# A change to a kernel

A Trainium2 kernel in raw Bass for eight cores. Each change is traced through the code before it is run; then its result is given, and at the end why.

## The inputs

From the reference program:

~~~python
kernel_name = 'mk_prb_d1_jaxref_1024_2ffdf8'
def setup_inputs(seed: int = 0):
    np.random.seed(seed)
    _w = jnp.asarray
    def _L0_attn_setup():
        import jax, jax.numpy as jnp
        import numpy as np
        D_MODEL = 1024
        D_STATE = 128
        D_CONV = 4
        EXPAND = 2
        HEADDIM = 64
        D_INNER = EXPAND * D_MODEL
        NHEADS = D_INNER // HEADDIM
        CONV_DIM = D_INNER + 2 * D_STATE
        D_IN_PROJ = 2 * D_INNER + 2 * D_STATE + NHEADS
        EPS = 1e-05
        B, L = (2, 4096)
        key = jax.random.key(seed)
        ks = jax.random.split(key, 8)
        return {'x': jax.random.normal(ks[0], (B, L, D_MODEL), dtype=jnp.float32), 'in_proj_w': jax.random.normal(ks[1], (D_MODEL, D_IN_PROJ), dtype=jnp.float32) * 0.02, 'conv_w': jax.random.normal(ks[2], (D_CONV, CONV_DIM), dtype=jnp.float32) * 0.2, 'conv_b': jnp.zeros((CONV_DIM,), dtype=jnp.float32), 'norm_w': jnp.ones((D_INNER,), dtype=jnp.float32), 'out_proj_w': jax.random.normal(ks[3], (D_INNER, D_MODEL), dtype=jnp.float32) * 0.02, 'dt_bias': jax.random.normal(ks[4], (NHEADS,), dtype=jnp.float32) * 0.1, 'A_log': jax.random.normal(ks[5], (NHEADS,), dtype=jnp.float32) * 0.1, 'D': jnp.ones((NHEADS,), dtype=jnp.float32)}
    _L0_attn_in = _L0_attn_setup()
    def _L0_ffn_setup():
        import jax, jax.numpy as jnp
        import numpy as np
        NUM_EXPERTS = 8
        TOP_K = 2
        N_EMBD = 1024
        B, T = (4, 2048)
        key = jax.random.key(seed)
        k_x, k_g, k_e = jax.random.split(key, 3)
        x = jax.random.normal(k_x, (B, T, N_EMBD), dtype=jnp.float32)
        scale = 1.0 / np.sqrt(N_EMBD)
        gate_w = jax.random.uniform(k_g, (NUM_EXPERTS, N_EMBD), dtype=jnp.float32, minval=-scale, maxval=scale)
        expert_w = jax.random.uniform(k_e, (NUM_EXPERTS, N_EMBD, N_EMBD), dtype=jnp.float32, minval=-scale, maxval=scale)
        return {'x': x, 'gate_w': gate_w, 'expert_w': expert_w}
    _L0_ffn_in = _L0_ffn_setup()
    _d = {
        "L0_attn_x": _L0_attn_in["x"],
        "L0_attn_in_proj_w": _L0_attn_in["in_proj_w"],
        "L0_attn_conv_w": _L0_attn_in["conv_w"],
        "L0_attn_conv_b": _L0_attn_in["conv_b"],
        "L0_attn_norm_w": _L0_attn_in["norm_w"],
        "L0_attn_out_proj_w": _L0_attn_in["out_proj_w"],
        "L0_attn_dt_bias": _L0_attn_in["dt_bias"],
        "L0_attn_A_log": _L0_attn_in["A_log"],
        "L0_attn_D": _L0_attn_in["D"],
        "L0_ffn_gate_w": _L0_ffn_in["gate_w"],
        "L0_ffn_expert_w": _L0_ffn_in["expert_w"],
    }
    _x0 = _d["L0_attn_x"]
    _d["L0_attn_x"] = jax.random.normal(jax.random.fold_in(jax.random.key(seed), 1), (8, 2048, 1024), dtype=_x0.dtype)
    del _x0
    return _d
~~~

## The kernel

This version passes the check below. Parts that the changes do not touch are left out, as marked.

~~~python
import numpy as np
import ml_dtypes
import concourse.bass as bass
import concourse.mybir as mybir
from concourse.bass_utils import run_bass_kernel_spmd
from contextlib import ExitStack
F32 = mybir.dt.float32
BF16 = mybir.dt.bfloat16
U32 = mybir.dt.uint32
I32 = mybir.dt.int32
BF = ml_dtypes.bfloat16
AF = mybir.ActivationFunctionType
ALU = mybir.AluOpType
AX = mybir.AxisListType
L = 2048
D = 1024
DI = 2048
NH = 32
HP = 64
NCH = 16
NK = 8
NE = 8
NSLOT = 39
EPS = 1e-5
NXC = 6
G_AFTER = [4, 7, 10, 13]
BT_AFTER = [17, 20]
XT_AFTER = [25, 27, 29, 31]
NXU = 36
NZU = 64
NZL = 6
NWT = 4
N_RANK = 9
N_SEG = 13
HOT_AT = [15, 17, 20, 22]
IDS_AT = [18, 20, 23, 25]
N_QUAD = 28
PE_SLOTS = range(3, 39, 4)
C_CW = 0
C_CB = 72
C_NW = 90
C_DTB = 106
C_ALOG = 138
C_DV = 170
C_IOTR = 202
C_J128 = 210
C_LT8 = 226
C_IOTS = 290
C_J128S = 330
C_IOTP = 370
C_CHK = 371
C_MSEG = 387
C_MAFT = 515
C_MMID = 643
C_QUAD = 771
C_END = 772
B_ID = 0
B_LTS = 128
B_ONE = 256
B_MLE = 384
B_IOT = 512
B_END = 640
def unit(n):
    return n // 2, n % 2
def z_after(n):
    return NCH + (NZU - NZL - NCH) * (n + 1) // NXU
class Ring:
    def __init__(self):
        self.n = 0
        self.of = {}
    def add(self, key):
        self.of[key] = self.n
        self.n += 1
def transpose_uses():
    r = Ring()
    for c in range(NCH):
        r.add(("xn", c))
    for n in range(NXU):
        if n == N_RANK:
            r.add(("rank", 0))
        if n == N_SEG:
            r.add(("seg", 0))
            r.add(("seg", 1))
        if n == IDS_AT[0]:
            r.add(("ids", 0))
        if n == N_QUAD:
            r.add(("quad", 0))
    for s in range(NSLOT):
        if s in PE_SLOTS:
            r.add(("slot", s))
        if s in G_AFTER:
            r.add(("g", G_AFTER.index(s)))
        if s in BT_AFTER:
            r.add(("bt", BT_AFTER.index(s)))
        if s in XT_AFTER:
            r.add(("xt", XT_AFTER.index(s)))
    return r
def build_nc():
    nc = bass.Bass("TRN2", target_bir_lowering=False,
                   dynamic_dma_scratch_size=2048)
    d = {}
    def di(name, shape, dt):
        d[name] = nc.dram_tensor(name, shape, dt, kind="ExternalInput").ap()
    di("x", [L, D], F32)
    di("wx", [18, 128, NK * 128], F32)
    di("wz", [4, 128, NK * 512], F32)
    di("wdg", [128, NK * 40], F32)
    di("wo", [16, 128, D], F32)
    di("we", [NE, 128, NK * D], F32)
    di("cf", [128, C_END], F32)
    di("cb", [128, B_END], BF16)
    out = nc.dram_tensor("out", [L, D], F32, kind="ExternalOutput").ap()
    xnd = nc.dram_tensor("xnd", [L, D], BF16, kind="Internal").ap()
    ysd = nc.dram_tensor("ysd", [NSLOT * 128, D], BF16, kind="Internal").ap()
    sxd = nc.dram_tensor("sxd", [DI, L], BF16, kind="Internal").ap()
    szd = nc.dram_tensor("szd", [NCH, 128, DI], BF16, kind="Internal").ap()
    tp = transpose_uses()
    with ExitStack() as top:
        E = top.enter_context
        def sem(name):
            return E(nc.semaphore(name))
        cf_ld = sem("cf_ld")
        id_ld = sem("id_ld")
        cb_ld = sem("cb_ld")
        wdg_ld = sem("wdg_ld")
        wt_ld = [sem("wt_ld%d" % i) for i in range(NWT)]
        wz_ld = [sem("wz_ld%d" % i) for i in range(2)]
        wq_ld = [sem("wq_ld%d" % i) for i in range(4)]
        we_ld = sem("we_ld")
# ... lines 130 to 173 left out
        st_tr = sem("st_tr")
        st_ev = sem("st_ev")
        sd_ev = sem("sd_ev")
        xp_ev = sem("xp_ev")
# ... lines 178 to 212 left out
        def at(name, cols, dt, off):
            return nc.alloc_sbuf_tensor_at(name, [128, cols], dt, offset=off)
        o = base
        CF = at("CF", C_END, F32, o)
        o += C_END * 4 + 52
        o = (o + 63) // 64 * 64
        CB = at("CB", B_END, BF16, o)
        o += B_END * 2
        WDG = at("WDG", NK * 40, BF16, o)
        o += NK * 40 * 2
        IDX4 = at("IDX4", 4 * 40, U32, o - NK * 40 * 2)
        EC = at("EC", 512, BF16, o)
        o += 1024
        DTER = at("DTER", 512, BF16, o)
        o += 1024
        WST = at("WST", 512, BF16, o)
        o += 1024
        WSL = at("WSL", 40, F32, o)
# ... lines 231 to 235 left out
        IDX = at("IDX", 40, U32, o)
        o += 192
        ESI = at("ESI", 64, I32, o)
        o += 256
        SS = at("SS", NCH, F32, o)
        o += 64
        RMS = at("RMS", NCH, F32, o)
        o += 64
        BST = at("BST", 12, F32, o)
        o += 64
        MV = at("MV", 2 * NCH, F32, o)
        o += 128
        RSTD = at("RSTD", NCH, F32, o)
        o += 64
        DVB = at("DVB", NH, BF16, o)
        o += 64
        NB = at("NB", NCH, F32, o)
        o += 64
        MHALF = at("MHALF", 1, F32, o)
        o += 64
        HALO = at("HALO", 19 * 4, BF16, o)
        o += 192
        BFM = at("BFM", L, BF16, o)
        o += L * 2
        CFM = at("CFM", L, BF16, o)
        o += L * 2
        BGO = o
        BTM = at("BTM", L, BF16, BGO)
        GT = at("GT", L, BF16, BGO + L * 2)
        SXF = [at("SXF%d" % i, D, BF16, BGO + i * 2048) for i in range(3)]
        ZST = [at("ZST%d" % i, 512, BF16, BGO + 6144 + i * 1024)
               for i in range(2)]
        o += L * 4
        XNO = o
        XN = at("XN", NK * L, BF16, XNO)
        WOUT = at("WOUT", 16 * D, BF16, XNO)
        o += NK * L * 2
        WEO = o
        WE = [at("WE%d" % k, NE * D, BF16, WEO + k * NE * D * 2)
              for k in range(NK)]
        o += NE * NK * D * 2
        def room(k, e):
            return WEO + (k * NE + e) * D * 2
        XR = [at("XR%d" % i, D, F32, room(i % 8, 2 * (i // 8)))
              for i in range(NCH)]
        WT = [at("WT%d" % i, NK * 128, BF16, room(i, 4)) for i in range(NWT)]
        XNT = [at("XNT%d" % i, D, BF16, room(i % 8, 6 + i // 8))
               for i in range(NCH)]
        DTR = at("DTR", 512, F32, room(0, 5))
        DTE = at("DTE", 512, F32, room(1, 5))
        DTF = at("DTF", 512, F32, room(2, 5))
        DTA = at("DTA", 512, F32, room(3, 5))
        r = room(4, 5)
        LOG = at("LOG", 128, F32, r)
        EQ = at("EQ", 128, F32, r + 512)
        PRI = at("PRI", 128, F32, r + 1024)
# ... lines 292 to 294 left out
        IDB = at("IDB", 80, BF16, r)
        SPR = at("SPR", 512, BF16, r + 512)
        LG2 = at("LG2", 128, F32, r + 512)
        POS = at("POS", 128, F32, r + 1024)
        MSUM = at("MSUM", 128, BF16, r + 1536)
        ANEG = at("ANEG", NH, F32, r + 1792)
        POSF = at("POSF", 32, F32, r + 1920)
        r = room(6, 5)
        CMP = at("CMP", 320, F32, r)
        TOP1 = at("TOP1", NCH, F32, r + 1280)
        TOP2 = at("TOP2", NCH, F32, r + 1344)
        MXP = at("MXP", NCH, F32, r + 1408)
        DLT = at("DLT", NCH, F32, r + 1472)
        NCNT = at("NCNT", 8, F32, r + 1536)
        SLT = at("SLT", 8, F32, r + 1568)
        SBAS = at("SBAS", 8, F32, r + 1600)
        SINC = at("SINC", 8, F32, r + 1632)
        ESF = at("ESF", 64, F32, r + 1728)
        E2 = at("E2", 512, BF16, room(7, 5))
        r = room(7, 5) + 1024
        SLOT = at("SLOT", 32, F32, r)
        OFFS = at("OFFS", 32, F32, r + 128)
        IDF = at("IDF", 40, F32, r + 256)
        W12 = at("W12", 32, F32, r + 448)
        WHI = at("WHI", 32, BF16, r + 576)
        WMID = at("WMID", 32, BF16, r + 640)
        WLO = at("WLO", 32, BF16, r + 704)
        WRES = at("WRES", 32, F32, r + 768)
        HIT = at("HIT", 320, BF16, room(0, 5))
        HOTP = [at("HOTP%d" % i, D, BF16, room(3, 5 + i)) for i in range(2)]
        HOTV = [at("HOTV%d" % i, 8 * 200, BF16, room(1 + i, 5))
                for i in range(2)]
        p = o
        XSTO = p
        XST = [at("XST%d" % i, D, BF16, p + i * 2048) for i in range(3)]
        SXF.append(at("SXF3", D, BF16, p + 4096))
        ZSTX = [at("ZSTX%d" % i, 512, BF16, p + i * 1024) for i in range(4)]
        p += 3 * 2048
        WZO = p
        WZ = [at("WZ%d" % i, NK * 512, BF16, p + i * 8192) for i in range(2)]
        p += 16384
        XB = [at("XB%d" % i, 1028, BF16, p + i * 2080) for i in range(2)]
        XTT = [at("XTT%d" % i, D, BF16, p + i * 2080) for i in range(2)]
        p += 2 * 2080
        ACC = [at("ACC%d" % i, D, F32, p + i * 4096) for i in range(2)]
        YST = [at("YST%d" % i, D, BF16, p + i * 2048) for i in range(2)]
        DTXO = p + 4096
        p += 8192
        ZST += [at("ZST%d" % i, 512, BF16, p + (i - 2) * 1024)
                for i in (2, 3)]
        XSP = at("XSP", D, BF16, p)
        p += 2 * 1024
        assert p <= nc.sbuf_usable_end, (p, nc.sbuf_usable_end)
        WOS = [at("WOS%d" % i, D, F32, WZO + i * 4096) for i in range(2)]
        SXO = [WZO + 8192, WZO + 12288]
        w = WEO
        def rooms(name, n, cols, dt, first=()):
            nonlocal w
            size = cols * (4 if dt == F32 else 2)
            made = []
            for i in range(n):
                if i < len(first):
                    made.append(at("%s%d" % (name, i), cols, dt, first[i]))
                else:
                    made.append(at("%s%d" % (name, i), cols, dt, w))
                    w += size
            return made
        XF = rooms("XF", 3, 2 * DI, BF16, [WZO])
        SX = rooms("SX", 2, DI, BF16, SXO)
        SZ = rooms("SZ", 3, DI, BF16)
        DTX = rooms("DTX", 2, DI, BF16, [DTXO, XSTO])
        XD = rooms("XD", 2, DI, BF16)
        XC = rooms("XC", NXC, D, F32)
        U = rooms("U", NXC, D, BF16)
        S = rooms("S", 2, DI, BF16)
        YB, T1, T2, SQJ = [rooms(n, 1, DI, BF16)[0]
                           for n in ("YB", "T1", "T2", "SQJ")]
        GG = rooms("GG", 2, DI, BF16)
        GTT = rooms("GTT", 2, DI, BF16)
        assert w <= WEO + 8 * 16384
        PA = E(nc.psum_tensor([128, 2048], F32))
        PT = E(nc.psum_tensor([128, 1024], F32))
        PZ = E(nc.psum_tensor([128, 1024], F32))
        PTB = PT[:].bitcast(BF16)
        ident = CB[:, B_ID:B_ID + 128]
        def v3(ap, a):
            return ap.rearrange("p (a b) -> p a b", a=a)
        def mid(ap, n, m):
            return ap.to_broadcast([128, m, n]).transpose([0, 2, 1])
        def inner(ap, n, m):
            return ap.to_broadcast([128, n, m])
        def tpb(key, bf=False):
            b = tp.of[key] % 2
            if bf:
                return PTB[:, b * 1024:(b + 1) * 1024]
            return PT[:, b * 512:(b + 1) * 512]
        STORED = [n for n in range(NXU) if unit(n)[0] >= 2]
        sx_no = {n: i for i, n in enumerate(STORED)}
        def read_out(key):
            kind, i = key
            if kind == "xn":
                return xn_ev, i + 1
            if kind == "seg":
                return (seg_exp, wst_ev)[i], 1
            if kind == "rank":
                return rank_ev, 1
            if kind == "ids":
                return ids_ev, 2
            if kind == "quad":
                return quad_ev, 1
            if kind == "g":
                return g_ev, i + 1
            if kind == "bt":
                return bt_ev, i + 1
            if kind == "xt":
                return sx_ev, i + 1
            return st_ev, i // 4 + 1
        tp_order = list(tp.of)
        def tp_wait(e, key):
            n = tp.of[key]
            if n >= 2:
                event, count = read_out(tp_order[n - 2])
                e.wait_ge(event, count)
        def pe_slots(s):
            return len([i for i in PE_SLOTS if i < s])
        def turned(e, s):
            if s in PE_SLOTS:
                e.wait_ge(xp_ev, pe_slots(s) + 1)
            else:
                e.wait_ge(sd_ev, s - pe_slots(s) + 1)
        def gathered(e, s):
            e.wait_ge(xs_ld[s % 3], sum(16 if i in PE_SLOTS else 64
                                        for i in range(s % 3, s + 1, 3)))
        def wt_of(ft):
            return ft % NWT, ft // NWT + 1
        def xf_of(p):
            b = 0 if p < 2 else (p - 1) % 3
            return b, (p + 1 if p < 2 else (p - 2) // 3 + (3 if b == 0 else 1))
        def z_buf(u):
            if u < NCH:
                return (ZST + ZSTX)[u % 8]
            return ZST[u % 4]
        def z_stored(e, u):
            if u < NCH:
                e.wait_ge(z0_st[u % 8], 16 * (u // 8 + 1))
            else:
                e.wait_ge(z_st[u % 4], 16 * ((u - NCH) // 4 + 1))
        def z_bank(u):
            if u == 2 or u == 3:
                return PA[:, (u - 2) * 512:(u - 1) * 512]
            return PZ[:, u % 2 * 512:(u % 2 + 1) * 512]
        def silu_out(n):
            ft, half = unit(n)
            if ft == 0:
                return BFM[:, half * D:(half + 1) * D]
            if ft == 1:
                return CFM[:, half * D:(half + 1) * D]
            return SXF[sx_no[n] % 4][:]
        def prog_sync(e):
            def tokens(c):
                e.dma_start(out=XR[c][:], in_=d["x"][c * 128:(c + 1) * 128, :]
                            ).then_inc(x_ld[c], 16)
            def store_x(n):
                m = sx_no[n]
                ft, half = unit(n)
                e.wait_ge(silu, n + 1)
                e.dma_start(out=sxd[(ft - 2) * 128:(ft - 1) * 128,
                                    half * D:(half + 1) * D],
                            in_=SXF[m % 4][:]).then_inc(sx_st[m % 4], 16)
            def store_z(u):
                blk, c = u // 16, u % 16
                e.wait_ge(z_ev, u + 1)
                e.dma_start(out=szd[c, :, blk * 512:(blk + 1) * 512],
                            in_=z_buf(u)[:]).then_inc(z_st[u % 4], 16)
            def all_stored():
                for i in range(4):
                    e.wait_ge(sx_st[i], 16 * 8)
                for u in range(NZU - 4, NZU):
                    z_stored(e, u)
            def store_tokens(c):
                e.wait_ge(xn_act, c + 1)
                e.dma_start(out=xnd[c * 128:(c + 1) * 128, :], in_=XNT[c][:]
                            ).then_inc(xnd_st, 16)
            tokens(0)
            e.dma_start(out=CB[:, 0:128], in_=d["cb"][:, 0:128]
                        ).then_inc(id_ld, 16)
            for c in range(1, NCH):
                tokens(c)
            e.dma_start(out=CF[:], in_=d["cf"]).then_inc(cf_ld, 16)
            e.dma_start(out=CB[:, 128:], in_=d["cb"][:, 128:]
                        ).then_inc(cb_ld, 16)
            for n in range(NXU + 1):
                if n >= 1 and n - 1 in sx_no:
                    store_x(n - 1)
                if n < NCH:
                    store_tokens(n)
                if n < NXU:
                    for u in range(z_after(n - 1), z_after(n)):
                        store_z(u)
            for u in range(z_after(NXU - 1), NZU):
                store_z(u)
            def out_weights(kt):
                if kt == 0:
                    e.wait_ge(z_mm, NZU)
                if kt >= 2:
                    e.wait_ge(wo_cast, kt - 1)
                e.dma_start(out=WOS[kt % 2][:], in_=d["wo"][kt]
                            ).then_inc(wo_ld[kt % 2], 16)
            def slot_out(s):
                b = s % 2
                e.wait_ge(e_ev, s + 1)
                e.dma_start(out=ysd[s * 128:(s + 1) * 128, :], in_=YST[b][:]
                            ).then_inc(ys_st[b], 16)
            def pair_x(p, j):
                b, nth = xf_of(p)
                if j == 0:
                    if p == 0:
                        all_stored()
                        e.wait_ge(wo_cast, 16)
                    if p == 2:
                        e.wait_ge(e_mm, NSLOT)
                    if p == 1:
                        e.wait_ge(x_tr, 4)
                    if p >= 4:
                        e.wait_ge(x_tr, 4 * p - 8)
                e.dma_start(
                    out=v3(XF[b][:], 16)[:, 4 * j:4 * j + 4, :],
                    in_=sxd.rearrange("(a q) t -> q a t", q=128)[
                        :, 4 * j:4 * j + 4, p * 256:(p + 1) * 256]
                ).then_inc(xf_ld[b], 16)
            def chunk_z(c):
                b = c % 3
                if c == 0:
                    e.wait_ge(e_mm, NSLOT)
                if c >= 3:
                    e.wait_ge(gate, c - 2)
                e.dma_start(out=SZ[b][:], in_=szd[c]).then_inc(sz_ld[b], 16)
            def chunk_res(c):
                b = c % NXC
                if c >= NXC:
                    e.wait_ge(out_st[b], 16 * (c // NXC))
                e.dma_start(out=XC[b][:], in_=d["x"][c * 128:(c + 1) * 128, :]
                            ).then_inc(xc_ld[b], 16)
            def chunk_out(c):
                b = c % NXC
                e.wait_ge(fin, c + 1)
                e.dma_start(out=out[c * 128:(c + 1) * 128, :], in_=XC[b][:]
                            ).then_inc(out_st[b], 16)
            def last_out():
                c = NCH - 1
                b = c % NXC
                for j in range(2):
                    sl = slice(j * 512, j * 512 + 512)
                    e.wait_ge(fin, NCH + j)
                    e.dma_start(out=out[c * 128:(c + 1) * 128, sl],
                                in_=XC[b][:, sl]).then_inc(out_st[b], 16)
            for s in range(NSLOT):
                if s < 16:
                    out_weights(s)
                if 19 <= s < 23:
                    pair_x(0, s - 19)
                if 32 <= s < 36:
                    pair_x(1, s - 32)
                slot_out(s)
            chunk_z(0)
            for j in range(4):
                pair_x(2, j)
            chunk_z(1)
            chunk_res(0)
            chunk_z(2)
            chunk_res(1)
            for j in range(4):
                pair_x(3, j)
            for c in range(NCH):
                if c + 3 < NCH:
                    chunk_z(c + 3)
                j = c % 2 * 2
                if 4 <= c // 2 + 3 < NCH // 2:
                    pair_x(c // 2 + 3, j)
                if c >= 1:
                    chunk_out(c - 1)
                if 4 <= c // 2 + 3 < NCH // 2:
                    pair_x(c // 2 + 3, j + 1)
                if c + 2 < NCH:
                    chunk_res(c + 2)
            last_out()
            for b in range(NXC):
                extra = 1 if b == (NCH - 1) % NXC else 0
                e.wait_ge(out_st[b], 16 * ((NCH - 1 - b) // NXC + 1 + extra))
        def prog_gpsimd(e):
            def proj_weights(ft):
                b, nth = wt_of(ft)
                if ft >= NWT:
                    e.wait_ge(xh_mm, 2 * (ft - NWT) + 2)
                e.dma_start(out=WT[b][:], in_=d["wx"][ft]
                            ).then_inc(wt_ld[b], 16)
            def z_weights(blk):
                if blk >= 2:
                    e.wait_ge(z_mm, 16 * (blk - 1))
                e.dma_start(out=WZ[blk % 2][:], in_=d["wz"][blk],
                            max_dma_last_dim=4096
                            ).then_inc(wz_ld[blk % 2], 16)
            def z_quarter(q):
                sl = slice(q * 1024, (q + 1) * 1024)
                e.dma_start(out=WZ[0][:, sl], in_=d["wz"][0][:, sl]
                            ).then_inc(wq_ld[q], 16)
            def expert_row(i, k):
                e.dma_start(out=WE[k][:, i * D:(i + 1) * D],
                            in_=d["we"][i][:, k * D:(k + 1) * D]
                            ).then_inc(we_ld, 16)
            def expert(i):
                for k in range(NK):
                    expert_row(i, k)
            def rstd_of(c):
                e.wait_ge(ln_st, c + 1)
                e.tensor_scalar(RSTD[:, c:c + 1], MV[:, 2 * c + 1:2 * c + 2],
                                EPS, None, ALU.add).then_inc(rstd, 1)
                e.wait_ge(rstd, 2 * c + 1)
                e.tensor_tensor(RSTD[:, c:c + 1], RSTD[:, c:c + 1], MHALF[:],
                                ALU.pow).then_inc(rstd, 1)
                e.wait_ge(rstd, 2 * c + 2)
            def shift_of(c):
                e.tensor_scalar(NB[:, c:c + 1], MV[:, 2 * c:2 * c + 1],
                                RSTD[:, c:c + 1], -1.0, ALU.mult, ALU.mult
                                ).then_inc(nbias, 1)
            def slot_in(s):
# ... lines 621 to 625 left out
                if s >= 3:
                    turned(e, s - 3)
                if s in PE_SLOTS:
                    e.indirect_dma_start(
                        out=XST[s % 3][:], out_offset=None, in_=xnd,
# ... lines 631 to 647 left out
            def store_z(u):
                e.wait_ge(z_ev, u + 1)
                e.dma_start(out=szd[u, :, 0:512], in_=z_buf(u)[:]
                            ).then_inc(z0_st[u % 8], 16)
# ... lines 652 to 671 left out
            EARLY = ([(i, k) for i in range(4) for k in range(NK)]
# ... lines 673 to 675 left out
            LATE = ([(6, k) for k in (1, 2, 3, 7)]
                    + [(5, k) for k in range(NK)])
            for n in range(NXU + 1):
# ... lines 679 to 705 left out
                if n == 33:
                    slot_in(0)
                    slot_in(1)
            for s in range(2, NSLOT):
                slot_in(s)
            def fetch_first(c):
                b = c % NXC
                if c == 0:
                    e.wait_ge(ys_st[0], 16 * 20)
                    e.wait_ge(ys_st[1], 16 * 19)
                if c >= NXC:
                    e.wait_ge(fin, c - NXC + 1)
                e.indirect_dma_start(
                    out=U[b][:], out_offset=None, in_=ysd,
                    in_offset=bass.IndirectOffsetOnAxis(
                        ap=PU1[:, c:c + 1], axis=0)).then_inc(y1_ld[b], 16)
            def add_second(c):
                b = c % NXC
                e.wait_ge(y1_ld[b], 16 * (c // NXC + 1))
                e.indirect_dma_start(
                    out=U[b][:], out_offset=None, in_=ysd,
                    in_offset=bass.IndirectOffsetOnAxis(
                        ap=PU2[:, c:c + 1], axis=0),
                    compute_op=ALU.add).then_inc(y2_add[b], 16)
# ... lines 730 to 743 left out
        def prog_tensor(e):
            def xn_transpose(c):
                e.wait_ge(xn_act, c + 1)
                if c == 0:
                    e.wait_ge(id_ld, 16)
                tp_wait(e, ("xn", c))
                dst = tpb(("xn", c), True)
                for k in range(NK):
                    li = e.transpose(dst[:, k * 128:(k + 1) * 128],
                                     XNT[c][:, k * 128:(k + 1) * 128], ident)
                li.then_inc(xn_tr, 1)
            def dt_gate(c):
                e.wait_ge(xn_ev, c + 1)
                if c == 0:
                    e.wait_ge(wdg_ld, 16)
                o_ = 1024 + c // 8 * 512 + c % 8 * 40
                dst = PA[:, o_:o_ + 40]
                for k in range(NK):
                    li = e.matmul(dst, XN[:, k * L + c * 128:
                                          k * L + (c + 1) * 128],
                                  WDG[:, k * 40:(k + 1) * 40],
                                  start=(k == 0), stop=(k == NK - 1))
                li.then_inc(dl_mm, 1)
# ... lines 767 to 805 left out
            def z_part(c, q):
                e.wait_ge(wq_ld[q], 16)
                for k in range(NK):
                    o_ = q * 1024 + k * 128
                    li = e.matmul(
                        z_bank(c)[:, q * 128:(q + 1) * 128],
                        XN[:, k * L + c * 128:k * L + (c + 1) * 128],
                        WZ[0][:, o_:o_ + 128],
                        start=(k == 0), stop=(k == NK - 1))
                if q == 3:
                    li.then_inc(z_mm, 1)
            def segments():
                e.wait_ge(dt_a, 1)
                tp_wait(e, ("seg", 0))
                e.matmul(tpb(("seg", 0)), CF[:, C_MSEG:C_MSEG + 128], DTA[:],
                         start=True, stop=True).then_inc(seg_mm, 1)
                tp_wait(e, ("seg", 1))
                dst = tpb(("seg", 1))
                e.matmul(dst[:, 0:480], CF[:, C_MAFT:C_MAFT + 128],
                         DTA[:, 0:480], start=True, stop=False)
                e.matmul(dst[:, 0:480], CF[:, C_MMID:C_MMID + 128],
                         DTA[:, 32:512], start=False, stop=True
                         ).then_inc(seg_mm, 1)
# ... lines 829 to 846 left out
            def slot_ids(g):
                if g == 0:
                    tp_wait(e, ("ids", 0))
                dst = tpb(("ids", 0))[:, 0:200]
                e.wait_ge(hot, g + 1)
                for i in range(8):
                    li = e.matmul(dst, HOTP[g % 2][:, i * 128:(i + 1) * 128],
                                  HOTV[g % 2][:, i * 200:(i + 1) * 200],
                                  start=(g == 0 and i == 0),
                                  stop=(g == 3 and i == 7))
                li.then_inc(ids_mm, 1)
            def quads():
                e.wait_ge(quad_in, 1)
                tp_wait(e, ("quad", 0))
                dst = tpb(("quad", 0))
                for g in range(4):
                    for j in range(2):
                        li = e.matmul(dst[:, g * 40:(g + 1) * 40],
                                      SPR[:, g * 128:(g + 1) * 128],
                                      IDB[:, j * 40:(j + 1) * 40],
                                      start=(j == 0), stop=(j == 1))
                li.then_inc(quad_mm, 1)
# ... lines 869 to 909 left out
            def products(q4):
                tp_wait(e, ("g", q4))
                dst = tpb(("g", q4))
                for j in range(4):
                    c = 4 * q4 + j
                    li = e.matmul(dst[:, j * 128:(j + 1) * 128],
                                  BFM[:, c * 128:(c + 1) * 128],
                                  CFM[:, c * 128:(c + 1) * 128],
                                  start=True, stop=True)
                li.then_inc(g_mm, 1)
            def b_transpose(i):
                tp_wait(e, ("bt", i))
                dst = tpb(("bt", i), True)
                for j in range(8):
                    c = 8 * i + j
                    li = e.transpose(dst[:, j * 128:(j + 1) * 128],
                                     BFM[:, c * 128:(c + 1) * 128], ident)
                li.then_inc(bt_tr, 1)
            def x_transpose(c, h):
# ... lines 929 to 933 left out
                else:
                    if c == 2:
                        e.wait_ge(st_ev, len(PE_SLOTS))
                        e.wait_ge(sx_ev, 4)
                    else:
# ... lines 939 to 945 left out
            def slot_transpose(s):
                e.wait_ge(xp_ev, pe_slots(s) + 1)
                tp_wait(e, ("slot", s))
                dst = tpb(("slot", s), True)
                for k in range(NK):
                    li = e.transpose(dst[:, k * 128:(k + 1) * 128],
                                     XSP[:, k * 128:(k + 1) * 128], ident)
                li.then_inc(st_tr, 1)
            def slot_expert(s):
# ... lines 955 to 958 left out
                else:
                    e.wait_ge(e_ev, s - 1)
                if s in PE_SLOTS:
                    e.wait_ge(st_ev, pe_slots(s) + 1)
                else:
                    e.wait_ge(sd_ev, s - pe_slots(s) + 1)
                reg = e.alloc_register("slot%d" % s)
                e.reg_load(reg, ESI[0:1, s:s + 1])
# ... lines 967 to 986 left out
            e.wait_ge(route, 1)
            for s in range(NSLOT):
                if s + 1 < NSLOT:
                    if s + 1 in PE_SLOTS:
                        slot_transpose(s + 1)
                    if s + 1 in G_AFTER:
# ... lines 993 to 999 left out
            def p_half(c, h):
                e.wait_ge(dtx, c + 1)
                if c == 0 and h == 0:
                    e.wait_ge(e_ev, NSLOT)
                    e.wait_ge(bt_ev, 2)
                if 2 * c + h > 0:
# ... lines 1006 to 1019 left out
            def y_half(c, h):
# ... lines 1021 to 1023 left out
                if c == 0 and h == 0:
                    e.wait_ge(dtx, 1)
                    e.wait_ge(e_ev, NSLOT - 1)
                    e.wait_ge(g_ev, 4)
                if 2 * c + h > 0:
# ... lines 1029 to 1043 left out
            def y_transpose(c):
                e.wait_ge(gate, c + 1)
                e.wait_ge(sx_ev, min(2 * c + 6, 2 * NCH))
                if c >= 1:
                    e.wait_ge(yt_ev, 2 * c)
                for k in range(16):
                    li = e.transpose(PTB[:, k * 128:(k + 1) * 128],
                                     GG[c % 2][:, k * 128:(k + 1) * 128],
                                     ident)
                    if k % 8 == 7:
                        li.then_inc(yt_tr, 1)
# ... lines 1055 to 1061 left out
                    order = [(k, j) for k in range(16) for j in range(2)]
                else:
                    order = [(k, j) for j in range(2) for k in range(16)]
                for k, j in order:
                    if k % 8 == 0 and j == 0:
                        e.wait_ge(yt_ev, 2 * c + k // 8 + 1)
                    if k == 8 and j == 0 and c + 3 < NCH:
                        x_transpose(c + 3, 0)
                        x_transpose(c + 3, 1)
                    li = e.matmul(PZ[:, j * 512:(j + 1) * 512],
                                  GTT[c % 2][:, k * 128:(k + 1) * 128],
                                  WOUT[:, k * D + j * 512:
                                       k * D + (j + 1) * 512],
                                  start=(k == 0), stop=(k == 15))
                    if c == NCH - 1 and k == 15:
                        li.then_inc(o_mm, 1)
                if c < NCH - 1:
                    li.then_inc(o_mm, 1)
            for c in range(NCH + 1):
                if c == 0:
                    y_half(0, 0)
                if c < NCH - 1:
                    p_half(c, 0)
                if 1 <= c < NCH:
                    y_half(c, 0)
                if c >= 1:
                    y_transpose(c - 1)
                if c < NCH - 1:
                    p_half(c, 1)
                if c < NCH:
                    y_half(c, 1)
                if c == 0:
                    x_transpose(2, 0)
                    x_transpose(2, 1)
                if c >= 1:
                    out_proj(c - 1)
        def prog_scalar(e):
            def normalise(c):
                e.wait_ge(nbias, c + 1)
                e.wait_ge(x_ld[c], 16)
                e.activation(XNT[c][:], XR[c][:], AF.Identity,
                             scale=RSTD[:, c:c + 1], bias=NB[:, c:c + 1]
                             ).then_inc(xn_act, 1)
            def x_out(n):
                ft, half = unit(n)
                b = n % 2
                ps = PA[:, b * 1024:(b + 1) * 1024]
                e.wait_ge(xh_mm, n + 1)
                if n >= 2:
                    e.wait_ge(conv, n - 1)
                if half == 0:
                    e.copy(HALO[:, (1 + ft) * 4:(2 + ft) * 4],
                           ps[:, 1020:1024]).then_inc(halo, 1)
                    e.copy(XB[b][:, 0:4], HALO[:, 0:4])
                else:
                    e.wait_ge(halo, ft + 1)
                    e.copy(XB[b][:, 0:4], HALO[:, (1 + ft) * 4:(2 + ft) * 4])
                e.copy(XB[b][:, 4:1028], ps).then_inc(xb_ev, 1)
                if n >= 2:
                    e.wait_ge(silu, n - 1)
                e.activation(ACC[b][:], ps, AF.Identity,
                             scale=CF[:, C_CW + ft * 4:C_CW + ft * 4 + 1],
                             bias=CF[:, C_CB + ft:C_CB + ft + 1]
                             ).then_inc(acc0, 1)
            def x_silu(n):
                e.wait_ge(conv, n + 1)
                m = sx_no.get(n, 0)
                if m >= 4:
                    e.wait_ge(sx_st[m % 4], 16 * (m // 4))
                e.activation(silu_out(n), ACC[n % 2][:], AF.Silu
                             ).then_inc(silu, 1)
            def z_out(u):
                e.wait_ge(z_mm, u + 1)
                if 16 <= u < 20:
                    z_stored(e, u - 8)
                elif u >= 20:
                    z_stored(e, u - 4)
                elif u >= 8:
                    z_stored(e, u - 8)
                e.activation(z_buf(u)[:], z_bank(u), AF.Silu
                             ).then_inc(z_ev, 1)
            def dt_out(h):
                e.wait_ge(dl_mm, 8 * (h + 1))
                src = v3(PA[:, 1024 + h * 512:1344 + h * 512], 8)
                e.copy(v3(DTR[:], NCH)[:, h * 8:(h + 1) * 8, :],
                       src[:, :, 0:32])
                e.copy(v3(LOG[:], NCH)[:, h * 8:(h + 1) * 8, :],
                       src[:, :, 32:40]).then_inc(dl_ev, 1)
            e.wait_ge(zero, 1)
            e.activation(WST[:, 0:1], HALO[:, 0:1], AF.Identity)
            for c in range(NCH):
                normalise(c)
                if c >= 4:
                    z_out(c - 4)
            dt_out(0)
            for u in range(NCH - 4, NCH):
                z_out(u)
            dt_out(1)
            e.wait_ge(cf_ld, 16)
            for n in range(NXU + 1):
                if n < NXU:
                    x_out(n)
                if n >= 1:
                    x_silu(n - 1)
                if n < NXU:
                    for u in range(z_after(n - 1), z_after(n)):
                        z_out(u)
                if n == 8:
                    e.activation(ANEG[:], CF[:, C_ALOG:C_ALOG + NH], AF.Exp
                                 ).then_inc(a_neg, 1)
                    e.wait_ge(dt_abs, 1)
                    e.activation(DTE[:], DTE[:], AF.Exp, scale=-1.0
                                 ).then_inc(dt_sp, 1)
                    e.wait_ge(top_dlt, 1)
                    e.activation(DLT[:], DLT[:], AF.Exp).then_inc(top_exp, 1)
                    e.wait_ge(dt_sp, 1)
                    e.activation(DTE[:], DTE[:], AF.Ln, bias=1.0
                                 ).then_inc(dt_sp, 1)
                if n == N_SEG:
                    e.wait_ge(seg_mm, 1)
                    e.activation(EC[:], tpb(("seg", 0)), AF.Exp)
                    e.activation(E2[:], tpb(("seg", 0)), AF.Exp, scale=-1.0
                                 ).then_inc(seg_exp, 1)
                    e.wait_ge(seg_mm, 2)
                    e.activation(WST[:, 0:480], tpb(("seg", 1))[:, 0:480],
                                 AF.Exp).then_inc(wst_ev, 1)
            def out_weight(kt):
                e.wait_ge(wo_ld[kt % 2], 16 * (kt // 2 + 1))
                e.activation(WOUT[:, kt * D:(kt + 1) * D], WOS[kt % 2][:],
                             AF.Identity, scale=CF[:, C_NW + kt:C_NW + kt + 1]
                             ).then_inc(wo_cast, 1)
            def slot_order(s):
                gathered(e, s)
                if s < 4:
                    for u in range(NZU - 4, NZU):
                        z_stored(e, u)
                if pe_slots(s) > 0:
                    e.wait_ge(st_tr, pe_slots(s))
                e.copy(XSP[:].rearrange("p (j i a) -> p j i a", j=NK, i=4),
                       XST[s % 3][:].rearrange("p (i j a) -> p j i a",
                                               i=4, j=NK)
                       ).then_inc(xp_ev, 1)
            def slot_t_out(s):
                e.wait_ge(st_tr, pe_slots(s) + 1)
                if s < 2:
                    e.wait_ge(conv, NXU - 1 + s)
                else:
                    e.wait_ge(e_mm, s - 1)
                e.copy(XTT[s % 2][:], tpb(("slot", s), True)
                       ).then_inc(st_ev, 1)
            def sx_out(c, h):
                e.wait_ge(x_tr, 2 * c + h + 1)
                if c >= 2:
                    e.wait_ge(xd, c - 1)
                if c < 2:
                    src = tpb(("xt", 2 * c + h), True)
                else:
                    src = PTB[:, h * 1024:(h + 1) * 1024]
                e.copy(SX[c % 2][:, h * 1024:(h + 1) * 1024], src
                       ).then_inc(sx_ev, 1)
            for u in range(z_after(NXU - 1), NZU):
                z_out(u)
            for s in range(NSLOT):
                if s + 2 in PE_SLOTS:
                    slot_order(s + 2)
                if s + 1 in PE_SLOTS:
                    slot_t_out(s + 1)
                if s + 1 in XT_AFTER:
                    i = XT_AFTER.index(s + 1)
                    sx_out(i // 2, i % 2)
                if 2 <= s < 18:
                    out_weight(s - 2)
            def y_out(c, h):
                e.wait_ge(y_mm, 2 * c + h + 1)
                if c >= 1:
                    e.wait_ge(t1, 2 * (c - 1) + h + 1)
                e.copy(YB[:, h * 1024:(h + 1) * 1024],
                       PA[:, 1024:2048]).then_inc(yb_ev, 1)
            def yt_out(c, h):
                e.wait_ge(yt_tr, 2 * c + h + 1)
                if c >= 2:
                    e.wait_ge(o_mm, c - 1)
                e.copy(GTT[c % 2][:, h * 1024:(h + 1) * 1024],
                       PTB[:, h * 1024:(h + 1) * 1024]).then_inc(yt_ev, 1)
            def square(c):
                e.wait_ge(gate, c + 1)
                e.activation(SQJ[:], GG[c % 2][:], AF.Square,
                             scale=float(DI ** -0.5),
                             accum_out=SS[:, c:c + 1]).then_inc(ssq, 1)
# ... lines 1251 to 1264 left out
        def prog_vector(e):
            def stats(c):
                e.wait_ge(x_ld[c], 16)
                e.drain()
                e.bn_stats(BST[:, 0:6], XR[c][:, 0:512])
                e.bn_stats(BST[:, 6:12], XR[c][:, 512:1024])
                e.drain()
                e.bn_aggr(MV[:, 2 * c:2 * c + 2], BST[:]).then_inc(ln_st, 1)
# ... lines 1273 to 1285 left out
            def xn_out(c):
                e.wait_ge(xn_tr, c + 1)
                e.tensor_copy(v3(XN[:], NK)[:, :, c * 128:(c + 1) * 128],
                              v3(tpb(("xn", c), True), NK)
                              ).then_inc(xn_ev, 1)
# ... lines 1291 to 1304 left out
            def dt_first():
                e.wait_ge(dl_ev, 2)
                e.tensor_tensor(v3(DTR[:], NCH), v3(DTR[:], NCH),
                                mid(CF[:, C_DTB:C_DTB + NH], NCH, NH), ALU.add)
                e.drain()
                e.scalar_tensor_tensor(DTE[:], DTR[:], -1.0, DTR[:],
                                       ALU.mult, ALU.max).then_inc(dt_abs, 1)
# ... lines 1312 to 1351 left out
            def dt_third():
                e.wait_ge(seg_exp, 1)
                e.tensor_tensor(DTER[:], E2[:], DTF[:], ALU.mult
                                ).then_inc(dec, 1)
# ... lines 1356 to 1429 left out
                ps = tpb(("ids", 0))
                e.tensor_copy(IDF[:], ps[:, 0:40])
                e.tensor_copy(WSL[:], ps[:, 80:120])
                e.drain()
                e.scalar_tensor_tensor(IDF[:], ps[:, 40:80], 128.0, IDF[:],
                                       ALU.mult, ALU.add)
                e.tensor_tensor(WSL[:], WSL[:], ps[:, 120:160], ALU.add)
                e.drain()
                e.tensor_copy(
                    SPR[:].rearrange("p (g i b) -> p g i b", g=4, i=4),
                    ident.rearrange("p (g b) -> p g b", g=4)
                    .to_broadcast([128, 4, 32, 4]).transpose([0, 1, 3, 2]))
                e.tensor_scalar(IDB[:, 0:40], ps[:, 0:40], 4.0, None, ALU.mult)
                e.tensor_scalar(IDB[:, 40:80], ps[:, 40:80], 512.0, None,
                                ALU.mult).then_inc(quad_in, 1)
                e.tensor_copy(IDX[:], IDF[:]).then_inc(ids_ev, 1)
                e.tensor_tensor(WSL[:], WSL[:], ps[:, 160:200], ALU.add
                                ).then_inc(ids_ev, 1)
            def quads_out():
                e.wait_ge(quad_mm, 1)
                e.wait_ge(dl_mm, NCH)
                e.tensor_scalar(IDX4[:], tpb(("quad", 0))[:, 0:160],
                                CF[:, C_QUAD:C_QUAD + 1], None, ALU.add
                                ).then_inc(quad_ev, 1)
            for c in range(NCH + 2):
                if c < NCH:
                    stats(c)
                if c == 1:
                    xn_out(0)
                if c >= 3:
                    xn_out(c - 2)
            e.wait_ge(cf_ld, 16)
            e.tensor_copy(DVB[:], CF[:, C_DV:C_DV + NH])
            for n in range(NXU):
                x_conv(n)
                if n == 4:
                    dt_first()
                if n == 6:
                    top_two()
                if n == 9:
                    dt_second()
                if n == 11:
                    positions()
                if n == N_SEG + 1:
                    dt_third()
                    e.wait_ge(cb_ld, 16)
                    e.wait_ge(seg_mm, 2)
                if n == HOT_AT[0]:
                    e.wait_ge(xnd_st, 16 * NCH)
                if n in HOT_AT:
                    one_hot(HOT_AT.index(n))
                if n == IDS_AT[3] + 1:
                    ids_out()
                if n == N_QUAD + 1:
                    quads_out()
            def products_out(q4):
                e.wait_ge(g_mm, q4 + 1)
                if q4 == 0:
                    for i in range(4):
                        e.wait_ge(sx_st[i], 16 * 8)
                    for u in range(NZU - 4, NZU):
                        z_stored(e, u)
                e.tensor_tensor(v3(GT[:, q4 * 512:(q4 + 1) * 512], 4),
                                v3(tpb(("g", q4)), 4),
                                mid(CB[:, B_MLE:B_MLE + 128], 4, 128),
                                ALU.mult).then_inc(g_ev, 1)
            def b_out(i):
                e.wait_ge(bt_tr, i + 1)
                e.tensor_copy(BTM[:, i * 1024:(i + 1) * 1024],
                              tpb(("bt", i), True)).then_inc(bt_ev, 1)
            def slot_turn(s):
                gathered(e, s)
                if s < 2:
                    e.wait_ge(conv, NXU - 1 + s)
                else:
                    e.wait_ge(e_mm, s - 1)
                e.transpose(
                    XTT[s % 2][:].rearrange("p (j g b) -> p j g b", j=NK, g=4),
                    XST[s % 3][:].rearrange("p (g j a) -> p j g a", g=4, j=NK)
                ).then_inc(sd_ev, 1)
            def slot_out(s):
                e.wait_ge(e_mm, s + 1)
                if s >= 2:
                    e.wait_ge(ys_st[s % 2], 16 * (s // 2))
                e.tensor_scalar(YST[s % 2][:],
                                PA[:, (s % 2) * 1024:(s % 2 + 1) * 1024],
                                WSL[:, s:s + 1], None, ALU.mult
                                ).then_inc(e_ev, 1)
            def decay_x(c):
                e.wait_ge(sx_ev, 2 * c + 2)
                if c == 1:
                    turned(e, NSLOT - 1)
                    turned(e, NSLOT - 3)
                if c >= 2:
                    e.wait_ge(y_mm, 2 * (c - 1))
                e.tensor_tensor(v3(DTX[c % 2][:], HP), v3(SX[c % 2][:], HP),
                                mid(DTER[:, c * NH:(c + 1) * NH], HP, NH),
                                ALU.mult).then_inc(dtx, 1)
            def skip_x(c):
                if c == 0:
                    e.wait_ge(e_mm, NSLOT)
                e.tensor_tensor(v3(XD[c % 2][:], HP), v3(SX[c % 2][:], HP),
                                mid(DVB[:], HP, NH), ALU.mult
                                ).then_inc(xd, 1)
            def state_new(c, h):
                e.wait_ge(p_mm, 2 * c + h + 1)
                sl = slice(h * 1024, (h + 1) * 1024)
                e.tensor_tensor(v3(S[(c + 1) % 2][:, sl], 32),
                                v3(PA[:, 0:1024], 32),
                                mid(WST[:, c * NH:(c + 1) * NH], 32, NH),
                                ALU.mult).then_inc(s_new, 1)
            def decay_y(c, h):
                e.wait_ge(yb_ev, 2 * c + h + 1)
                sl = slice(h * 1024, (h + 1) * 1024)
                e.tensor_tensor(v3(T1[:, sl], 32), v3(YB[:, sl], 32),
                                mid(EC[:, c * NH:(c + 1) * NH], 32, NH),
                                ALU.mult).then_inc(t1, 1)
            def gating(c):
                b = c % 3
                e.drain()
                e.tensor_tensor(T2[:], T1[:], XD[c % 2][:], ALU.add)
                e.wait_ge(sz_ld[b], 16 * (c // 3 + 1))
                if c >= 2:
                    e.wait_ge(ssq, c - 1)
                    e.wait_ge(yt_tr, 2 * (c - 1))
                e.drain()
                e.tensor_tensor(GG[c % 2][:], T2[:], SZ[b][:], ALU.mult
                                ).then_inc(gate, 1)
            def residual(c):
                b = c % NXC
                e.wait_ge(rms, c + 1)
                e.wait_ge(xc_ld[b], 16 * (c // NXC + 1))
                e.wait_ge(o_mm, c + 1)
                e.scalar_tensor_tensor(XC[b][:], PZ[:], RMS[:, c:c + 1],
                                       XC[b][:], ALU.mult, ALU.add
                                       ).then_inc(o_ev, 1)
            def expert_sum(c):
                b = c % NXC
                e.wait_ge(xc_ld[b], 16 * (c // NXC + 1))
                e.wait_ge(y2_add[b], 16 * (c // NXC + 1))
                e.drain()
                e.tensor_tensor(XC[b][:], U[b][:], XC[b][:], ALU.add
                                ).then_inc(u_sum if c == NCH - 1 else fin, 1)
            def last_residual():
                c = NCH - 1
                b = c % NXC
                e.wait_ge(rms, c + 1)
                e.drain()
                for j in range(2):
                    sl = slice(j * 512, j * 512 + 512)
                    e.wait_ge(o_mm, NCH + j)
                    e.scalar_tensor_tensor(XC[b][:, sl], PZ[:, sl],
                                           RMS[:, c:c + 1], XC[b][:, sl],
                                           ALU.mult, ALU.add
                                           ).then_inc(fin, 1)
            slot_turn(0)
            slot_turn(1)
            for s in range(NSLOT):
                if s + 1 in G_AFTER:
                    products_out(G_AFTER.index(s + 1))
                if s + 1 in BT_AFTER:
                    b_out(BT_AFTER.index(s + 1))
                slot_out(s)
                if s + 2 < NSLOT and s + 2 not in PE_SLOTS:
                    slot_turn(s + 2)
                if s == 35:
                    decay_x(0)
                if s == 37:
                    decay_x(1)
            skip_x(0)
            for c in range(NCH + 2):
                if c < NCH - 1:
                    state_new(c, 0)
                if 2 <= c <= NCH:
                    residual(c - 2)
                if c < NCH:
                    decay_y(c, 0)
                if c < NCH - 1:
                    state_new(c, 1)
                if c < NCH:
                    decay_y(c, 1)
                    gating(c)
                if 2 <= c + 1 < NCH:
# ... lines 1613 to 1628 left out
def _perm():
    f = np.arange(DI)
    return (f % NH) * HP + f // NH
# ... lines 1632 to 1667 left out
    def f32(a):
        return np.asarray(a, dtype=np.float32)
# ... lines 1670 to 1672 left out
    def tiles(w, n, f):
        return np.ascontiguousarray(
            w.reshape(NK, 128, n, f).transpose(2, 1, 0, 3)
            .reshape(n, 128, NK * f))
# ... lines 1677 to 1697 left out
def kernel(**inputs):
    x, shared = make_inputs(**inputs)
    nc = build_nc()
    in_maps = [dict(shared, x=np.ascontiguousarray(x[b])) for b in range(8)]
    res = run_bass_kernel_spmd(nc, in_maps, core_ids=list(range(8)))
    return np.stack([r["out"] for r in res.results]).astype(np.float32)
~~~

## The check

Each version is built for the chip and then run in the instruction-level simulator with its race detector on. The run must end, and the outputs must be finite and agree with the reference within bounds. A version can fail by a data race, a semaphore race, a deadlock, NaN or inf, wrong values, a read of memory that it has not written, or a refusal by the build. The simulator fills memory that was never written with NaN and refuses most reads of bytes that still belong to an earlier tile.

## Change 1, to the kernel above

~~~diff
--- before.py
+++ after.py
@@ -35,7 +35,7 @@
 HOT_AT = [15, 17, 20, 22]
 IDS_AT = [18, 20, 23, 25]
 N_QUAD = 28
-PE_SLOTS = range(3, 39, 4)
+PE_SLOTS = range(1, 39, 2)
 C_CW = 0
 C_CB = 72
 C_NW = 90
@@ -486,8 +486,9 @@
             for n in range(NXU + 1):
                 if n >= 1 and n - 1 in sx_no:
                     store_x(n - 1)
-                if n < NCH:
-                    store_tokens(n)
+                if n < NCH // 2:
+                    store_tokens(2 * n)
+                    store_tokens(2 * n + 1)
                 if n < NXU:
                     for u in range(z_after(n - 1), z_after(n)):
                         store_z(u)
@@ -1150,9 +1151,9 @@
             e.wait_ge(zero, 1)
             e.activation(WST[:, 0:1], HALO[:, 0:1], AF.Identity)
             for c in range(NCH):
-                normalise(c)
                 if c >= 4:
                     z_out(c - 4)
+                normalise(c)
             dt_out(0)
             for u in range(NCH - 4, NCH):
                 z_out(u)
~~~

### Trace

1. The diff.
 - Hunk 1: `PE_SLOTS` goes from 3, 7, …, 35 (9 slots) to 1, 3, …, 37 (19 slots). It touches the ring `tp`, `pe_slots`, `turned`, `gathered`, `read_out`, XSP, XTT, XST and the semaphores xp_ev, st_tr, st_ev, sd_ev.
 - Hunk 2: sync stores the XNT tiles two per trip, trips 0 to 7. It touches xnd and xnd_st.
 - Hunk 3: scalar runs `z_out(c - 4)` before `normalise(c)`. It touches z_ev, xn_act, z_mm and the z buffers.

2. The new ring. Indices 0–15 are xn, 16 rank, 17–18 seg, 19 ids, 20 quad. Then slot 1 is 21, slot 3 is 22, g0 is 23, slot 5 is 24, slot 7 is 25, g1 is 26, slot 9 is 27, g2 is 28, slot 11 is 29, slot 13 is 30, g3 is 31. The last is slot 37 at 49. Both sides call `tpb`, so the banks agree.

3. `read_out` ends with `return st_ev, i // 4 + 1`. For the old slots 3, 7, 11 this gave 1, 2, 3. Now slot 1 gives 1, slot 3 gives 1 (its own increment is the 2nd), slot 5 gives 2 (3rd), slot 37 gives 10 (19th). Does PE overwrite an unread PT bank? Slot 5 (24) follows slot 3 (22) in its bank and waits only for st_ev 1. However, `slot_transpose(5)` is issued in trip s=4, and `slot_expert(3)` ran in trip 3 with `e.wait_ge(st_ev, pe_slots(s) + 1)`, that is 2. g1 (26) follows slot 5 (24); it is issued in trip 6, after `slot_expert(5)` waited for 3. A late case, xt0 (40) after slot 23 (38), is covered by `slot_expert(23)` as well. The count is wrong, but the earlier wait on the same queue covers these reuses.

4. Who fills XSP for each PE slot? Only `slot_order`, with `.then_inc(xp_ev, 1)`. Its one printed call is `if s + 2 in PE_SLOTS: slot_order(s + 2)` inside `for s in range(NSLOT)`. Trip 0 tests 2, which is not a member; trip 1 tests 3 and orders slot 3; trip 35 orders slot 37. Slot 1 would need s = -1. With the old first slot 3, trip 1 was enough; now slot 1 has no order call. Before the loop, the printed scalar code has only the `z_out` tail.

5. Scalar trip 0 goes on to `if s + 1 in PE_SLOTS: slot_t_out(s + 1)`, so `slot_t_out(1)`, whose first line is `e.wait_ge(st_tr, pe_slots(s) + 1)`, st_tr >= 1. The only increment of st_tr printed is at the end of `slot_transpose`.

6. PE trip 0: s + 1 = 1 is in PE_SLOTS, so `slot_transpose(1)` starts with `e.wait_ge(xp_ev, pe_slots(s) + 1)`, xp_ev >= 1. The first xp_ev increment is `slot_order(3)` in scalar trip 1, behind `slot_t_out(1)` in scalar's queue. PE waits for xp_ev, scalar waits for st_tr, and neither advances. This is a closed cycle.

7. Can anything else raise xp_ev or st_tr? Vector calls `slot_turn(0)` and `slot_turn(1)` unconditionally; these raise sd_ev only. `slot_turn(1)` is a stray turn of slot 1 into XTT[1]; its gather wait is `xs_ld[1] >= 16` and its overlay wait is `conv` 36. Scalar's `slot_t_out(1)` would write XTT[1] too, unordered with vector, but it never gets past its st_tr wait.

8. Gpsimd: `slot_in(3)` needs `turned(0)`, sd_ev 1, and proceeds. `slot_in(4)` needs `turned(1)`, xp_ev 1, and stops. So XST[1] is not overwritten. Vector's `slot_out(0)` waits for e_mm 1, which comes after PE's stuck `slot_transpose(1)`.

9. Hunk 2: trip 0 stores 0 and 1, trip 3 stores 6 and 7, trip 7 stores 14 and 15; all 16 are covered. Each waits `xn_act, c + 1`. Vector waits for the full `xnd_st, 16 * NCH` = 256, so completion order is irrelevant. The first `store_x` is at n = 5 for unit 4, after all tokens up to 9; scalar finishes every normalise before any `x_silu`, so no wait turns back.

10. Hunk 3: at c = 4 scalar waits z_mm 1 before `normalise(4)`; at c = 15 it waits z_mm 12 before raising xn_act to 16. If PE issued `xn_transpose(c)` before the z tile c - 4, this would itself be a cycle. PE's phase order and `z_proj` are left out, so this stays open. Its buffer waits are unchanged inside `z_out`: u = 8 waits for the store of u = 0.

11. Left out: the body of `slot_in`, parts of `slot_expert`, `z_proj`, and PE's early loop. None of them is scalar code ahead of its slot loop.

12. Weighing. The cycle in steps 4–6 is met on every schedule that reaches the expert phase. The possible cycle in hunk 3 would be earlier but is of the same kind. The duplicate XTT[1] write lies behind the stuck wait. The forecast is a deadlock between PE's `slot_transpose(1)` and scalar's `slot_t_out(1)`.

Verdict before the run: it deadlocks (chance of passing: 2 in 100).

### Result

The version deadlocked.

~~~text
DeadlockException: Deadlock detected!
simulate(): machine quiescent with 5 timeline(s) still parked — deadlock:
  Core 0: PE waits for ACT, ACT waits for PE.
  Core 0: PE is stuck at I-1995 (EventSemaphore, just before kernel.py:952): xp_ev (Sem190) is 0 and must be >= 1. ACT I-7752 (TensorCopy, kernel.py:1201) would add 1, but comes 9 instructions after I-7743, where ACT is stuck; 17 more instructions would add to it.
  Core 0: ACT is stuck at I-7743 (EventSemaphore, just before kernel.py:1211): st_tr (Sem187) is 0 and must be >= 1. PE I-2004 (Matmult, kernel.py:952) would add 1, but comes 9 instructions after I-1995, where PE is stuck; 18 more instructions would add to it.
  Core 0: SP is stuck at I-9091 (EventSemaphore, just before kernel.py:507): e_ev (Sem198) is 0 and must be >= 1. DVE I-6522 (TensorScalarPtr, kernel.py:1515) would add 1, but comes 1 instruction after I-6521, where DVE is stuck; 38 more instructions would add to it.
  Core 0: PL is stuck at I-8507 (EventSemaphore, just before kernel.py:639): xp_ev (Sem190) is 0 and must be >= 1. ACT I-7752 (TensorCopy, kernel.py:1201) would add 1, but comes 9 instructions after I-7743, where ACT is stuck; 17 more instructions would add to it.
  Core 0: DVE is stuck at I-6521 (EventSemaphore, just before kernel.py:1515): e_mm (Sem197) is 0 and must be >= 1. PE I-2062 (Matmult, kernel.py:973) would add 1, but comes 48 instructions after I-1995, where PE is stuck; 38 more instructions would add to it.
~~~

## Trying a fix

Steps 4 to 6 found it: xp_ev at 0 is the missing `slot_order(1)`, and st_tr at 0 is `slot_t_out(1)` waiting on PE. The repair supplies that call, drops the stray `slot_turn(1)` of step 7 and corrects the `read_out` count of step 3.

~~~diff
--- before.py
+++ after.py
@@ -409,5 +409,5 @@
             if kind == "xt":
                 return sx_ev, i + 1
-            return st_ev, i // 4 + 1
+            return st_ev, pe_slots(i) + 1
         tp_order = list(tp.of)
         def tp_wait(e, key):
@@ -1223,4 +1223,5 @@
             for u in range(z_after(NXU - 1), NZU):
                 z_out(u)
+            slot_order(1)
             for s in range(NSLOT):
                 if s + 2 in PE_SLOTS:
@@ -1585,5 +1586,4 @@
                                            ).then_inc(fin, 1)
             slot_turn(0)
-            slot_turn(1)
             for s in range(NSLOT):
                 if s + 1 in G_AFTER:
~~~

`slot_order(1)` raises xp_ev to 1 before scalar reaches `slot_t_out(1)`, and its s < 4 branch guards the XSP overlay. Without `slot_turn(1)`, sd_ev counts only even slots. The exact st_ev counts are reached in earlier scalar trips. XST[1], reused by DTX1, is covered through e_mm 38. The left-out parts of `slot_in` and `slot_expert` remain the risk; they likely need no change. Chance of passing: 85 in 100.

The patched version passed the check.

The run confirms that the three edits together break the cycle; it does not test any edit or hunk alone, and the patched version was not run on a chip. The patch cures the fault and keeps all 19 members of `PE_SLOTS`; its only added call is slot 1's ordering ahead of the loop. `decay_x(1)` needs no mending, but its `turned` waits name slots 38 and 36, so slot 37's XST[1] is covered through the `e_mm` wait of `slot_out(37)` ahead of it on vector, and that rests on the partly left-out `slot_expert`.

## Why change 1 failed

The deciding rule comes from the code: each in-order queue waits for an increment queued behind the other's wait. Scalar orders a slot two trips ahead and copies it out one trip ahead, so a loop that starts at trip 0 needs a prologue for any member below 2.

Before the change the first member was 3, ordered in trip 1 and copied out in trip 2. The same waits would hang a chip; the Trainium skill's page on debugging hangs lists an unsatisfiable set of semaphore waits as a cause (not run).

The trace in hindsight. The forecast of the deadlock was right. Steps 4 to 6 decided it, and they hold.

Step 3's reuse argument rests partly on the order of `slot_expert` in partly left-out PE lines; the patched version no longer needs it, because `read_out` now gives the exact count. Step 10's doubt about scalar's early order is settled: scalar and PE both reached the slot loop, so that hunk made no cycle.

Step 7's second writer of XTT[1], scalar's `slot_t_out(1)`, was real in the code but its copy was never reached; vector, stuck at `slot_out(0)`, had already issued `slot_turn(1)`. The patched version keeps scalar's write and drops vector's. Had only the missing order call been added, both would have written XTT[1] with nothing printed to order them. Step 8's stop of Pool at `turned(1)` is confirmed by the message.

To carry over. When a set of indices handled by a look-ahead loop (`s + 2 in PE_SLOTS`) is widened downwards, check that its first member is reached by every stage of the loop, and that a prologue such as `slot_turn(1)` does not still claim it.
